# A change to a kernel

A Trainium2 kernel in raw Bass. Each change is traced through the code before it is run; then its result is given, and at the end why.

## The inputs

From the reference program:

~~~python
kernel_name = 'mk_seq_postln_d1_jaxref_r4_d54b74'
_drawn_inputs = setup_inputs
def setup_inputs(seed: int=0):
    np.random.seed(seed)
    _w = jnp.asarray
    def _L0_attn_setup():
        import jax, jax.numpy as jnp
        import numpy as np
        DIM = 256
        B, N = (8, 1024)
        EPS = 1e-06
        key = jax.random.key(seed)
        k1, k2, k3, k4 = jax.random.split(key, 4)
        x = jax.random.normal(k1, (B, N, DIM), dtype=jnp.float32)
        s = 1.0 / np.sqrt(DIM)
        W_qkv = jax.random.uniform(k2, (3 * DIM, DIM), jnp.float32, -s, s)
        W_out = jax.random.uniform(k3, (DIM, DIM), jnp.float32, -s, s)
        b_out = jax.random.uniform(k4, (DIM,), jnp.float32, -s, s)
        return {'x': x, 'W_qkv': W_qkv, 'W_out': W_out, 'b_out': b_out}
    _L0_attn_in = _L0_attn_setup()
    def _L0_ffn_setup():
        import jax, jax.numpy as jnp
        import numpy as np
        B, T, D, E, H, K = (4, 512, 256, 8, 512, 2)
        key = jax.random.key(seed)
        k0, k1, k2, k3 = jax.random.split(key, 4)
        x = jax.random.normal(k0, (B, T, D), dtype=jnp.float32)
        router_w = jax.random.normal(k1, (E, D), dtype=jnp.float32) * D ** (-0.5)
        w1 = jax.random.normal(k2, (E, D, H), dtype=jnp.float32) * D ** (-0.5)
        w2 = jax.random.normal(k3, (E, H, D), dtype=jnp.float32) * H ** (-0.5)
        return {'x': x, 'router_w': router_w, 'w1': w1, 'w2': w2}
    _L0_ffn_in = _L0_ffn_setup()
    _d = {'L0_attn_x': _L0_attn_in['x'], 'L0_attn_W_qkv': _L0_attn_in['W_qkv'], 'L0_attn_W_out': _L0_attn_in['W_out'], 'L0_attn_b_out': _L0_attn_in['b_out'], 'L0_ffn_router_w': _L0_ffn_in['router_w'], 'L0_ffn_w1': _L0_ffn_in['w1'], 'L0_ffn_w2': _L0_ffn_in['w2']}
    _x0 = _d['L0_attn_x']
    _d['L0_attn_x'] = jax.random.normal(jax.random.fold_in(jax.random.key(seed), 1), (2, 4096, 256), dtype=_x0.dtype)
    del _x0
    return _d
def setup_inputs(seed=0):
    import zlib
    import numpy as np
    out = dict(_drawn_inputs(seed))
    spreads = {}
    factors = {}
    for name, (base, spread) in spreads.items():
        noise = np.random.default_rng([zlib.crc32(name.encode()), seed]).standard_normal(out[name].shape)
        drawn = base * np.exp(spread * noise) if base else spread * noise
        out[name] = jnp.asarray(drawn.astype(out[name].dtype))
    for name, factor in factors.items():
        out[name] = (out[name] * factor).astype(out[name].dtype)
    return out
~~~

## The kernel

This version passes the check below. Parts that the changes do not touch are left out, as marked.

~~~python
import concourse.bass as bass
from concourse import mybir
from contextlib import ExitStack
def linear_attention_then_top2_experts(nc, x_in, w_qkv, w_out, b_out, router_w, w1_in, w2_in, out):
    f32, f32r, f16, bf16, i32 = mybir.dt.float32, mybir.dt.float32r, mybir.dt.float16, mybir.dt.bfloat16, mybir.dt.int32
    ALU = mybir.AluOpType
    ACT = mybir.ActivationFunctionType
    AX = mybir.AxisListType
    ds = bass.ds
    P = 128
    B, T, D = x_in.shape
    E, _, H = w1_in.shape
    DC, HC = D // P, H // P
# ... lines 14 to 20 stand in the diff
    EW = DC * 2 * H
    ROW = D + 4
    EPS, EPS_LN = 1e-6, 1e-5
    XS = 2048.0
    R_SCALE = 2.0 ** -27
    TINY = 2.0 ** -100
    FAR = float(1 << 20)
    xf = x_in.rearrange("b (n p) d -> p (b n) d", p=P)
    of = out.rearrange("b (n p) d -> p (b n) d", p=P)
    x_slots = nc.dram_tensor("x_slots", (NS * P, ROW), f32, kind="Internal").ap()
    y_rows = nc.dram_tensor("y_rows", (2 * B * T, D), f32, kind="Internal").ap()
    xs_v = x_slots.rearrange("(j p) c -> p j c", p=P)
    yr_v = y_rows.rearrange("(k n p) d -> p k n d", k=2, p=P)
    ctx = ExitStack()
    with ctx:
        def sb(name, shape, dt):
            return ctx.enter_context(nc.sbuf_tensor(name, shape, dt))
        def sem(name):
            return ctx.enter_context(nc.semaphore(name))
        X = sb("X", [P, B * NT, ROW], f32)
        XH = X[:, :, :].bitcast(f16)
        W1 = sb("W1", [P, E, DC, 2, H], f16)
        W2 = sb("W2", [P, E, HC, 2, D], f16)
        W1f = W1[:, :, :, :, :].rearrange("p e c s h -> p (e c s h)")
        W2f = W2[:, :, :, :, :].rearrange("p e c s h -> p (e c s h)")
        STG = sb("STG", [P, 2, 1024], f32)
        ST2 = [STG[:, :, :].rearrange("p k (a d) -> p (k a) d", d=D), X[:, (B * NG - 2) * GT:B * NG * GT, 0:D]]
        X1 = STG[:, :, :].rearrange("p u (t d) -> p u t d", t=GT)
        Qb = sb("Qb", [P, DC * T], f32)
        Q = Qb[:, :].rearrange("p (c t) -> p c t", c=DC)
        RQK = Qb[:, T // 2:T // 2 + 4 * D].rearrange("p (a d) -> p a d", a=4)
        RR = Qb[0:E, 3 * T // 4:3 * T // 4 + D]
        W1w, W2w = W1f.bitcast(f32), W2f.bitcast(f32)
        EWw = W1w.shape[1] // E
        RVO = W1w[:, (E - 1) * EWw:E * EWw].rearrange("p (a d) -> p a d", a=4)
# ... lines 56 to 74 left out
        XR = sb("XR", [P, B, NT, E], f32)
        ZL = sb("ZL", [P, GT, E], f32)
        MEAN = sb("MEAN", [P, NT], f32)
        VAR = sb("VAR", [P, NT], f32)
        SD = sb("SD", [P, NT], f32)
        RSTD = sb("RSTD", [P, NT], f32)
# ... lines 81 to 94 left out
        TN = NT * E
        SMALL = STW[:, 0:12 * NT].rearrange("p (k t) -> p k t", t=NT)
        MX, CM, SL, GA = SMALL[:, 0:2, :], SMALL[:, 2:4, :], SMALL[:, 4:6, :], SMALL[:, 6:12, :]
        AT = 12 * NT
        TA = STW[:, AT:AT + TN].rearrange("p (t e) -> p t e", e=E)
        TB = STW[:, AT + TN:AT + 2 * TN].rearrange("p (t e) -> p t e", e=E)
        CMP = STW[:, AT:AT + ST * E].rearrange("p (j e) -> p j e", e=E)
        assert AT + max(2 * TN, ST * E) <= GT * D
# ... lines 103 to 105 left out
        MK = sb("MK", [P, E, NT], bf16)
        ONE = sb("ONE", [P, 1], f32)
        IDX = sb("IDX", [P, B, 2, NT], i32)
        CNT = sb("CNT", [P, E], f32)
        CI = sb("CI", [P, E], i32)
        NTL = sb("NTL", [P, E], f32)
        TBI = sb("TBI", [P, E], f32)
        TBX = sb("TBX", [P, E], f32)
        OFF = sb("OFF", [P, E], f32)
        PD = sb("PD", [P, 3, E], f32)
        PIDX = sb("PIDX", [P, B, E], i32)
        SE = sb("SE", [P, E], f32)
        EIDF = sb("EIDF", [P, NS], f32)
        EID = sb("EID", [P, NS], i32)
        REV = sb("REV", [P, E], f32)
        TOK = sb("TOK", [P, B * NT], f32)
        JROW = sb("JROW", [P, ST], f32)
        PCOL = sb("PCOL", [P, 1], f32)
        MT = sb("MT", [P, 2, 2], f32)
        YID = sb("YID", [P, 8, 1], i32)
        GATE = sb("GATE", [P, 8], f32)
        cut = [0]
        def region(words):
            a = cut[0]
            cut[0] += words
            return Qb[:, a:a + words]
        XG = region(8 * ROW).rearrange("p (j c) -> p j c", j=8)
        XGH = XG.bitcast(f16)
        XTF = region(2 * DC * P).bitcast(f16).rearrange("p (u s) -> p u s", u=2)
        RL = region(2 * H).rearrange("p (u h) -> p u h", u=2)
        H32 = region(2 * H).rearrange("p (u h) -> p u h", u=2)
        HHL = region(2 * H).bitcast(f16).rearrange("p (u s h) -> p u s h", u=2, s=2)
        YS = region(4 * D).rearrange("p (j d) -> p j d", j=4)
        C6 = region(4 * 6).rearrange("p (u d) -> p u d", u=4)
        CV = region(4 * 2).rearrange("p (u d) -> p u d", u=4)
        CW = region(4 * 8).rearrange("p (u d) -> p u d", u=4)
        YG = KS[:, :, :, :].rearrange("p u t d -> p (u t d)").rearrange("p (u k d) -> p u k d", u=4, k=2)
        SF = STW[:, 0:4 * D].rearrange("p (u d) -> p u d", u=4)
        OF = STW[:, 4 * D:8 * D].rearrange("p (u d) -> p u d", u=4)
        assert cut[0] <= DC * T
# ... lines 146 to 151 stand in the diff
        s_raw, s_late, s_bias = sem("s_raw"), sem("s_late"), sem("s_bias")
        s_x = [sem(f"s_x{i}") for i in range(4)]
        s_w = [[sem(f"s_w{u}{k}") for k in range(2)] for u in range(2)]
        s_tail = sem("s_tail")
        const_done, pool_chain, setup_chain = sem("const_done"), sem("pool_chain"), sem("setup_chain")
        set_mm, set_ev = sem("set_mm"), sem("set_ev")
        xt_mm, xt_ev, xl_ev, k_mm, k_ev, q_mm, q_ev, kx_mm, b_add = (sem(n) for n in (
            "xt_mm", "xt_ev", "xl_ev", "k_mm", "k_ev", "q_mm", "q_ev", "kx_mm", "b_add"))
        m_mm, m_ev = sem("m_mm"), sem("m_ev")
        w_max, w_all, w_scale, w_scaled, w_hi, w_lo, w_step = (sem(n) for n in ("w_max", "w_all", "w_scale", "w_scaled", "w_hi", "w_lo", "w_step"))
        u_mm, z_step, x2_pair, x2_done, st_done, mv_done, var_rdy, sd_rdy, nw_step, rs_rdy, x1_rdy, hi_rdy, lo_rdy = (sem(n) for n in (
            "u_mm", "z_step", "x2_pair", "x2_done", "st_done", "mv_done", "var_rdy", "sd_rdy", "nw_step", "rs_rdy", "x1_rdy", "hi_rdy", "lo_rdy"))
        r_step, ex_in, ex_out, mask_rdy, cnt_mm, cnt_used, r_done = (sem(n) for n in (
            "r_step", "ex_in", "ex_out", "mask_rdy", "cnt_mm", "cnt_used", "r_done"))
        s_scat = [sem(f"s_scat{b}") for b in range(B)]
        s_g = [sem(f"s_g{i}") for i in range(4)]
        t_mm, t_ev, z_mm, z_ev, rt_mm, sq_ev, h_cp, h_ev, y_mm, y_ev, meta, meta_step = (sem(n) for n in (
            "t_mm", "t_ev", "z_mm", "z_ev", "rt_mm", "sq_ev", "h_cp", "h_ev", "y_mm", "y_ev", "meta", "meta_step"))
        s_y = [sem(f"s_y{i}") for i in range(4)]
        s_yg = [sem(f"s_yg{i}") for i in range(4)]
        s_o = [sem(f"s_o{i}") for i in range(4)]
        c_step, c_var, c_sd, cn_step, c_rs, c_out = (sem(n) for n in ("c_step", "c_var", "c_sd", "cn_step", "c_rs", "c_out"))
        s_yt = [sem(f"s_yt{i}") for i in range(2)]
        s_ot = [sem(f"s_ot{i}") for i in range(2)]
        yg_step, y_sum, o_mm = sem("yg_step"), sem("y_sum"), sem("o_mm")
        kap_step, b_own, zl_step, xr_done = sem("kap_step"), sem("b_own"), sem("zl_step"), sem("xr_done")
        pad_rdy, eid_rdy, y_sum0 = sem("pad_rdy"), sem("eid_rdy"), sem("y_sum0")
        block = ctx.enter_context(nc.Block())
        PAIRS = NT // 2
        GAPS = 5
        GAP_K2 = 5
        MIX = PAIRS // GAPS
        assert PAIRS == GAPS * MIX + 1
        def mixed(gi):
            return isinstance(gi, int) and NG <= gi < NG + MIX
        def pairs_of(g):
            return range(min(GAPS * g, PAIRS), min(GAPS * (g + 1), PAIRS))
        def parts_of(e, u, k):
            W, C = ((W1, DC), (W2, HC))[k]
            staged = ST2[u][:, 4 * k:4 * k + 4, :].rearrange("p (c a) d -> p c a d", c=C)
            return staged, *(W[:, ds(e, 1), :, s, :].rearrange("p o c (a d) -> p (o c) a d", d=D) for s in range(2))
        def each_group(eng, body):
            body(0, 0)
            body(1, 1)
            with eng.Fori(1, NG // 2) as i:
                for u in range(2):
                    body(i * 2 + u, u)
        @block.sync
        def _(sp):
            sp.dma_start(RQK[:, :, :], w_qkv[0:2 * D, :].rearrange("(a p) d -> p a d", p=P)).then_inc(s_raw, 16)
            sp.dma_start(RR[:, :], router_w).then_inc(s_raw, 16)
            for g in range(2):
# ... lines 204 to 219 stand in the diff
                sp.dma_start(X[:, g * GT:(g + 1) * GT, 0:D], xf[:, g * GT:(g + 1) * GT, :]).then_inc(s_x[g], 16)
            def load_x(gi):
                k = gi % 4
                sp.wait_ge(s_x[k], gi // 4 * 16)
                sp.dma_start(X[:, gi * GT:(gi + 1) * GT, 0:D], xf[:, gi * GT:(gi + 1) * GT, :]).then_inc(s_x[k], 16)
            for gi in range(4, B * NG - 2):
                load_x(gi)
            with sp.Fori(1, E // 2) as i:
                for u in range(2):
                    load_expert(i * 2 + u, u)
            sp.wait_ge(w_lo, 2 * E)
            for gi in range(B * NG - 2, B * NG):
# ... lines 232 to 241 stand in the diff
                sp.dma_start(XG[:, 2 * v:2 * v + 2, :], xs_v[:, ds(q * 2, 2), :]).then_inc(s_g[v], 16)
            for v in range(4):
                load_pair(v, v, False)
# ... lines 245 to 250 stand in the diff
                    sp.wait_ge(c_step, n * 3 - 11)
                sp.dma_start(YG[:, u, :, :], yr_v[:, :, ds(n, 1), :].rearrange("p k o d -> p k (o d)")).then_inc(s_yg[u], 16)
# ... lines 253 to 275 stand in the diff
                sp.dma_start(of[:, NT + g * GT:NT + (g + 1) * GT, :], KS[:, g % 2, :, :]).then_inc(s_ot[g % 2], 16)
            for g in range(NG):
                if g >= 2:
                    sp.wait_ge(s_yt[g % 2], 32 * (g // 2))
                for k in range(2):
                    sp.dma_start(YW[g // 4][:, g % 4, k, :, :],
                                 yr_v[:, k, NT + g * GT:NT + (g + 1) * GT, :]).then_inc(s_yt[g % 2], 16)
                if g >= 3:
                    store_group(g - 3)
            for g in range(NG - 3, NG):
                store_group(g)
            for v in range(4):
                sp.wait_ge(s_o[v], 16 * NT // 4)
            for v in range(2):
                sp.wait_ge(s_ot[v], 16 * NG // 2)
        @block.gpsimd
        def _(pool):
            nc.gpsimd.memset(ID[:], 0.0)
            nc.gpsimd.memset(UPPER[:], 1.0)
            nc.gpsimd.memset(PADROW[:], 0.0).then_inc(pool_chain, 1)
            pool.wait_ge(pool_chain, 1)
            nc.gpsimd.affine_select(out=ID[:], in_=ID[:], compare_op=ALU.not_equal, fill=1.0, base=0,
                                    pattern=[[-1, P]], channel_multiplier=1)
            nc.gpsimd.affine_select(out=UPPER[:], in_=UPPER[:], compare_op=ALU.is_gt, fill=0.0, base=0,
                                    pattern=[[1, P]], channel_multiplier=-1)
            nc.gpsimd.memset(PADROW[:, D:D + 1], FAR)
            nc.gpsimd.memset(PADROW[:, D + 1:D + 2], -1.0)
            nc.gpsimd.iota(REV[:], [[-1, E]], base=E, channel_multiplier=0, allow_small_or_imprecise_dtypes=True)
            nc.gpsimd.iota(TOK[:], [[P, B * NT]], base=0, channel_multiplier=1, allow_small_or_imprecise_dtypes=True)
            nc.gpsimd.iota(JROW[:], [[1, ST]], base=0, channel_multiplier=0, allow_small_or_imprecise_dtypes=True)
            nc.gpsimd.iota(PCOL[:], [[0, 1]], base=0, channel_multiplier=1,
                           allow_small_or_imprecise_dtypes=True).then_inc(const_done, 1)
            def add_bias(gi):
                pool.wait_ge(kx_mm, gi + 1)
                nc.gpsimd.tensor_tensor(X[:, gi * GT:(gi + 1) * GT, 0:D], X[:, gi * GT:(gi + 1) * GT, 0:D],
                                        BB[:, :].rearrange("p (o d) -> p o d", o=1).broadcast_to([P, GT, D]), ALU.add).then_inc(b_add, 1)
            for e in range(E):
                pool.wait_ge(w_max, e * 2 + 2)
                nc.gpsimd.partition_all_reduce(AMX[:, :], AM[:, :], P, bass.bass_isa.ReduceOp.absmax).then_inc(w_all, 1)
                if e >= 1:
                    add_bias(e - 1)
                for k in range(2):
                    staged, high, low = parts_of(e, e % 2, k)
                    pool.wait_ge(w_hi, 2 * e + k + 1)
                    nc.gpsimd.tensor_tensor(low, staged, high, ALU.subtract).then_inc(w_lo, 1)
            add_bias(NG - 1)
            def low_part(g):
                pool.wait_ge(hi_rdy, g + 1)
                nc.gpsimd.tensor_tensor(XH[:, g * GT:(g + 1) * GT, D:2 * D], X1[:, g % 2, :, :],
                                        XH[:, g * GT:(g + 1) * GT, 0:D], ALU.subtract).then_inc(lo_rdy, 1)
            for g in range(MIX + 1):
                for p in pairs_of(g):
                    if p % 2 == 0 and p >= 2:
                        low_part(p // 2 - 1)
                if g == MIX:
                    low_part(NG - 1)
                add_bias(NG + g)
            def scatter_tile(b, t, k):
                nc.gpsimd.indirect_dma_start(
                    out=x_slots, out_offset=bass.IndirectOffsetOnAxis(ap=IDX[:, b, k, t:t + 1], axis=0),
                    in_=X[:, t + b * NT, :], in_offset=None).then_inc(s_scat[b], 16)
            def scatter_padding(b):
                pool.wait_ge(pad_rdy, b + 1)
                for e in range(E):
                    nc.gpsimd.indirect_dma_start(
                        out=x_slots, out_offset=bass.IndirectOffsetOnAxis(ap=PIDX[:, b, e:e + 1], axis=0),
                        in_=PADROW[:, :], in_offset=None, bounds_check=NS * P - 1, oob_is_err=False).then_inc(s_scat[b], 16)
            def scatter_result(j, v):
                pool.wait_ge(y_ev, j + 1)
                nc.gpsimd.indirect_dma_start(
# ... lines 346 to 352 stand in the diff
                    scatter_tile(0, t, k)
            scatter_padding(0)
            EARLY = 14
            for j in range(EARLY):
                scatter_result(j, j % 4)
            pool.wait_ge(r_done, 2)
            scatter_padding(1)
            j = EARLY
            for t in range(NT):
                for k in range(2):
                    scatter_tile(1, t, k)
                for k in range(2 if t % 4 == 3 else 1):
                    scatter_result(j, j % 4)
# ... lines 366 to 372 stand in the diff
                    nc.gpsimd.tensor_tensor(YG[:, u, 0, :], YG[:, u, 0, :], YG[:, u, 1, :], ALU.add).then_inc(yg_step, 1)
                    pool.wait_ge(yg_step, 2 * n + 1)
                    nc.gpsimd.tensor_tensor(YG[:, u, 1, :], XH[:, n, 0:D], XH[:, n, D:2 * D], ALU.add).then_inc(yg_step, 1)
            for g in range(1, NG):
                y = YW[g // 4][:, g % 4, :, :, :]
                pool.wait_ge(s_yt[g % 2], 32 * (g // 2 + 1))
                nc.gpsimd.tensor_tensor(y[:, 0, :, :], y[:, 0, :, :], y[:, 1, :, :], ALU.add).then_inc(y_sum, 1)
        @block.tensor
        def _(pe):
            def transpose_rows(bank, rows):
                for a in range(2):
                    for c in range(DC):
                        last = nc.tensor.transpose(PS[:, bank, c * D + a * P:c * D + (a + 1) * P], rows[:, a, c * P:(c + 1) * P], ID[:])
                last.then_inc(set_mm, 1)
            pe.wait_ge(const_done, 1)
            pe.wait_ge(s_raw, 32)
            transpose_rows(6, RQK[:, 2:4, :])
            for c in range(DC):
                last = nc.tensor.transpose(PS[:, 5, c * E:(c + 1) * E], RR[:, c * P:(c + 1) * P], ID[0:E, 0:E])
            last.then_inc(set_mm, 1)
            transpose_rows(7, RQK[:, 0:2, :])
            def setup_after_0():
                pe.wait_ge(s_late, 32)
                pe.wait_ge(set_ev, 4)
                pe.wait_ge(q_ev, 2)
                for n in range(2):
                    for f in range(DC):
                        nc.tensor.matmul(PS[:, 5, n * E:(n + 1) * E], LB[:, n, f, :], RT[:, f, :],
                                         start=(f == 0), stop=(f == DC - 1))
                transpose_rows(4, RVO[:, 2:4, :])
            def setup_after_1():
                pe.wait_ge(q_ev, 4)
                for e in range(DC):
                    for f in range(DC):
                        last = nc.tensor.matmul(PS[:, 4, e * E:(e + 1) * E], RVO[:, 2 + f, e * P:(e + 1) * P], RT[:, f, :],
# ... lines 408 to 415 left out
            def transpose_x(gi, k):
                pe.wait_ge(s_x[k], 16 * (gi // 4 + 1) if isinstance(gi, int) else (gi - k) * 4 + 16)
# ... lines 418 to 435 left out
            def project(gi, u, gap=lambda k: None):
                g, first = gi % NG, gi == 0
                pe.wait_ge(xt_ev, gi * 2 + 2)
                pe.wait_ge(xl_ev, gi * 2 + 2)
                for t in range(GT):
                    if not (first and t < 2):
# ... lines 442 to 451 left out
                for m in range(DC):
                    if not first:
# ... lines 454 to 464 left out
                if not mixed(gi) and gi + 1 < B * NG:
# ... lines 466 to 530 left out
            def slots_transpose(j, v, first=False):
                if v % 2 == 0:
                    pe.wait_ge(s_g[v // 2], 16 * (j // 8 + 1) if isinstance(j, int) else (j - v) * 2 + 16)
                if not first:
# ... lines 535 to 540 left out
            def first_product(j, v, w, first=False):
                pe.wait_ge(t_ev, j + 1)
                if not first:
# ... lines 544 to 552 left out
            def relu_transpose(j, v, first=False):
                pe.wait_ge(z_ev, j + 1)
                if not first:
                    pe.wait_ge(sq_ev, j - 1)
                for c in range(HC):
                    last = nc.tensor.transpose(PS[:, 4 + v % 2, c * P:(c + 1) * P], RL[:, v % 2, c * P:(c + 1) * P], ID[:])
                last.then_inc(rt_mm, 1)
            def second_product(j, v, w, first=False):
                pe.wait_ge(h_ev, j + 1)
                if not first:
                    pe.wait_ge(y_ev, j - 1)
                n = 0
                for c in range(HC):
                    for hp, wp in THREE:
                        last = nc.tensor.matmul(PS[:, 6 + v % 2, 0:D], HHL[:, v % 2, hp, c * P:(c + 1) * P],
                                                W2f[:, ds(w + (2 * c + wp) * D, D)],
                                                start=(n == 0), stop=(n == 3 * HC - 1))
                        n += 1
                last.then_inc(y_mm, 1)
            def weights_of(first, n):
                return nc.values_load_multi_w_load_instructions(
                    EID[0:1, ds(first, n)], engines=[mybir.EngineType.PE], min_val=0, max_val=(E - 1) * EW,
                    skip_runtime_bounds_check_because="route() counts from 1 to E experts at or before each tile")[1]
            def step(s, k, w1, w2):
                known = isinstance(s, int)
                if known and s == COUNT_STEP + 1:
                    pe.wait_ge(cnt_used, 2)
                if not known or s < NS:
                    slots_transpose(s, k, first=known and s < 2)
                if not known or 0 <= s - 1 < NS:
                    first_product(s - 1, (k - 1) % 8, w1, first=known and s - 1 < 2)
                if not known or 0 <= s - 2 < NS:
                    relu_transpose(s - 2, (k - 2) % 8, first=known and s - 2 < 2)
                if known and s == COUNT_STEP:
                    pe.wait_ge(t_ev, s + 1)
                    count_slots(1)
                if not known or 0 <= s - 3 < NS:
                    second_product(s - 3, (k - 3) % 8, w2, first=known and s - 3 < 2)
            for i in range(PEEL // 8):
                first = max(8 * i - 3, 0)
# ... lines 593 to 605 stand in the diff
                    pe.wait_ge(x1_rdy, B * NG + g - 1)
                if g == 0:
                    pe.wait_ge(y_sum0, 1)
                else:
                    pe.wait_ge(y_sum, g)
                for t in range(GT):
                    n, bank = NT + g * GT + t, PS[:, 4 * (g % 2) + t, 0:D]
                    nc.tensor.matmul(bank, ID16[:], XH[:, n, 0:D], start=True, stop=False)
                    nc.tensor.matmul(bank, ID16[:], XH[:, n, D:2 * D], start=False, stop=False)
                    nc.tensor.matmul(bank, ID[:], YW[g // 4][:, g % 4, 0, t, :], start=False, stop=True).then_inc(o_mm, 1)
        @block.scalar
        def _(act):
            def sums_part(gi):
                for c in range(DC):
                    act.wait_ge(xt_mm, gi * 2 + (c + 1))
                    nc.scalar.copy(XT[:, 0, c, :], PS[:, c, :]).then_inc(xt_ev, 1)
            def expert_part(e, u, k):
                act.wait_ge(w_scale, e + 1)
                staged, high, low = parts_of(e, u, k)
                nc.scalar.activation(staged, staged, ACT.Copy, scale=SG[:, 0, k:k + 1]).then_inc(w_scaled, 1)
                act.wait_ge(w_scaled, e * 2 + (k + 1))
                nc.scalar.copy(high, staged).then_inc(w_hi, 1)
            def norm_sqrt(gi):
                act.wait_ge(var_rdy, gi + 1)
                own = slice(gi % NG * GT, (gi % NG + 1) * GT)
                nc.scalar.activation(SD[:, own], VAR[:, own], ACT.Sqrt).then_inc(sd_rdy, 1)
            def norm_x1(gi):
                u = gi % 2
                act.wait_ge(rs_rdy, gi + 1)
                if gi >= 2:
                    act.wait_ge(lo_rdy, gi - 1)
                for t in range(GT):
                    last = nc.scalar.activation(X1[:, u, t, :], X[:, gi * GT + t, 0:D],
                                                ACT.Identity, bias=NB[:, u, t:t + 1], scale=RS2[:, u, t:t + 1])
                last.then_inc(x1_rdy, 1)
# ... lines 641 to 650 left out
            with act.Fori(0, NG // 2) as i:
# ... lines 652 to 677 left out
                norm_apply(NG + g - 1)
            norm_apply(2 * NG - 1)
            def act_relu(j, v):
                act.wait_ge(z_mm, j + 1)
                if not (isinstance(j, int) and j < 2):
                    act.wait_ge(rt_mm, j - 1)
                nc.scalar.activation(RL[:, v % 2, :], PS[:, 2 + v % 2, :], ACT.Relu, scale=R_SCALE).then_inc(z_ev, 1)
            def act_square(j, v):
                act.wait_ge(rt_mm, j + 1)
                if not (isinstance(j, int) and j < 2):
                    act.wait_ge(h_ev, j - 1)
                nc.scalar.activation(H32[:, v % 2, :], PS[:, 4 + v % 2, :], ACT.Square).then_inc(sq_ev, 1)
            def act_step(s, k, pair=None):
                known = isinstance(s, int)
                if not known or 0 <= s - 1 < NS:
                    act_relu(s - 1, (k - 1) % 8)
                if not known or 0 <= s - 2 < NS:
                    act_square(s - 2, (k - 2) % 8)
                if not known or 0 <= s - 3 < NS:
                    j, v = s - 3, (k - 3) % 8
                    act.wait_ge(y_mm, j + 1)
                    if v % 2 == 0:
                        act.wait_ge(meta, j // 2 + 1 if known else pair)
                    if not (known and j < 4):
                        act.wait_ge(s_y[v % 4], 16 * (j // 4) if known else (j - v % 4) * 4)
                    nc.scalar.activation(YS[:, v % 4, :], PS[:, 6 + v % 2, 0:D], ACT.Copy, scale=GATE[:, v:v + 1]).then_inc(y_ev, 1)
            def out_sqrt(n, u):
                act.wait_ge(c_var, n + 1)
                nc.scalar.activation(CW[:, u, 1:2], CW[:, u, 0:1], ACT.Sqrt).then_inc(c_sd, 1)
            def out_apply(n, u):
                act.wait_ge(c_rs, n + 1)
                if not (isinstance(n, int) and n < 4):
                    act.wait_ge(s_o[u], 16 * (n // 4) if isinstance(n, int) else (n - u) * 4)
                nc.scalar.activation(OF[:, u, :], SF[:, u, :], ACT.Identity, bias=CW[:, u, 7:8], scale=CW[:, u, 6:7]).then_inc(c_out, 1)
            for s in range(PEEL):
# ... lines 713 to 719 stand in the diff
                for k in range(8):
                    act_step(i * 8 + k, k, pair=i * 4 + ((k - 3) // 2 + 1))
                    if k % 2 == 1:
# ... lines 723 to 733 stand in the diff
                act.wait_ge(rs_rdy, B * NG + g + 1)
                if g >= 2:
                    act.wait_ge(s_ot[u], 16 * (g // 2))
                for t in range(GT):
                    last = nc.scalar.activation(KS[:, u, t, :], PS[:, 4 * u + t, 0:D], ACT.Identity,
                                                bias=NB[:, u, t:t + 1], scale=RS2[:, u, t:t + 1])
                last.then_inc(x1_rdy, 1)
            for g in range(NG):
                norm_sqrt(B * NG + g)
                out_group(g)
        @block.vector
        def _(dve):
            V = nc.vector
            def bc(ap, shape):
                return ap.broadcast_to(shape)
            nc.vector.memset(ONESB[:], 1.0)
            nc.vector.memset(ONE[:], 1.0)
            nc.vector.memset(X[:, :, D:D + 1], 1.0)
            nc.vector.memset(X[:, :, D + 1:D + 2], 0.0)
            dve.wait_ge(const_done, 1)
            V.tensor_copy(ID16[:], ID[:]).then_inc(setup_chain, 1)
            def two(bank):
                return PS[:, bank, :].rearrange("p (c d) -> p c d", c=DC)
            def router_part(bank):
                return PS[:, bank, 0:DC * E].rearrange("p (c d) -> p c d", c=DC)
            dve.wait_ge(set_mm, 1)
            V.tensor_copy(WKR[:, 0, :, 0:D], two(6)).then_inc(setup_chain, 1)
            dve.wait_ge(setup_chain, 2)
            V.tensor_tensor(WKR[:, 1, :, 0:D], two(6), WKR[:, 0, :, 0:D], ALU.subtract).then_inc(set_ev, 1)
            dve.wait_ge(set_mm, 2)
            V.tensor_copy(WKR[:, 0, :, D:DR], router_part(5)).then_inc(setup_chain, 1)
            dve.wait_ge(setup_chain, 3)
            V.tensor_tensor(WKR[:, 1, :, D:DR], router_part(5), WKR[:, 0, :, D:DR], ALU.subtract)
            V.tensor_copy(RT[:, :, :], router_part(5)).then_inc(set_ev, 1)
            dve.wait_ge(set_mm, 3)
# ... lines 769 to 783 left out
            def expert_max(e, u, k):
                n = (32, 16)[k]
                dve.wait_ge(s_w[u][k], n * (e // 2 + 1) if isinstance(e, int) else (e - u) * (n // 2) + n)
                if k == 0 and not (isinstance(e, int) and e == 0):
                    dve.wait_ge(w_all, e)
                V.tensor_reduce(AM[:, k:k + 1], ST2[u][:, 4 * k:4 * k + 4, :], AX.XY, ALU.max, apply_absolute_value=True).then_inc(w_max, 1)
            def expert_scale(e):
# ... lines 791 to 799 left out
                if not (isinstance(e, int) and e == 0):
                    dve.wait_ge(w_hi, e * 2)
                V.tensor_scalar(SG[:, 0, :], SG[:, 1, :], 2.0 ** 14, None, ALU.mult).then_inc(w_scale, 1)
            def expert_gap(gi, u, k):
# ... lines 804 to 809 left out
                if k == 4 and isinstance(gi, int):
# ... lines 811 to 816 left out
            def sums_part(gi, u, b, gap):
                first = isinstance(gi, int) and gi < 2
                for t in range(GT):
                    dve.wait_ge(k_mm, gi * GT + (t + 1))
                    if t == 0 and not first:
# ... lines 822 to 832 left out
                if not (isinstance(gi, int) and gi == B * NG - 1):
# ... lines 834 to 924 left out
            def inverse_std(b, g, scale=XS, beside=lambda t: None):
# ... lines 926 to 939 left out
                if b < B:
# ... lines 941 to 951 left out
            TE = [P, NT, E]
# ... lines 953 to 994 left out
            def route_counts(b):
                dve.wait_ge(cnt_mm, b + 1)
                then(V.tensor_tensor_scan(flat(SI[:, :, :]), ONE[:, 0:1].broadcast_to([P, E * NT]), PS[:, 1, COUNTS], 0.0, ALU.mult, ALU.add))
                then(V.tensor_tensor(flat(SX[:, :, :]), flat(SI[:, :, :]), PS[:, 1, COUNTS], ALU.subtract))
                V.tensor_copy(SE[:, :], start_e)
                then(V.tensor_tensor(CNT[:, :], SI[:, :, NT - 1:NT].rearrange("p e o -> p (e o)"), start_e, ALU.subtract))
                V.tensor_tensor(flat(SX[:, :, :]), flat(SX[:, :, :]), PS[:, 0, COUNTS], ALU.add).then_inc(cnt_used, 1)
            def route_slots_a(b):
# ... lines 1003 to 1007 left out
                then(V.tensor_scalar(PD[:, 0, :], TBX[:, :], float(P), float(b * ST * P), ALU.mult, ALU.add))
# ... lines 1009 to 1025 left out
            def route_tables_b(b):
                then(V.tensor_tensor(CMP[:, :, :], bc(JROW[:, :].rearrange("p (j o) -> p j o", o=1), [P, ST, E]),
                                     bc(TBX[:, :].rearrange("p (o e) -> p o e", o=1), [P, ST, E]), ALU.is_ge))
                own = slice(b * ST, (b + 1) * ST)
# ... lines 1030 to 1041 left out
            def route_rows(b):
                rows = slice(b * NT, (b + 1) * NT)
# ... lines 1044 to 1097 left out
            def rows_out(j, v, first=False):
                dve.wait_ge(t_mm, j + 1)
                if not first:
                    dve.wait_ge(z_mm, j - 1)
                V.tensor_copy(XTF[:, v % 2, :], PS16[:, v % 2, 0:2 * D]).then_inc(t_ev, 1)
            def pair_meta(q, v):
                j = 2 * v
                if not (isinstance(q, int) and q < 4):
# ... lines 1106 to 1109 left out
                V.scalar_tensor_tensor(out=YID[:, j:j + 2, :].rearrange("p j o -> p (j o)"), in0=MT[:, 0, :], scalar=float(B * T),
# ... lines 1111 to 1116 left out
            def split_h(j, v, first=False):
                dve.wait_ge(sq_ev, j + 1)
                if not first:
# ... lines 1120 to 1123 left out
            def dve_step(s, k, pair=None):
                known = isinstance(s, int)
                if not known or s < NS:
                    rows_out(s, k, first=known and s < 2)
                    if k % 2 == 1:
                        pair_meta(s // 2 if known else pair, k // 2)
                if not known or 0 <= s - 2 < NS:
                    split_h(s - 2, (k - 2) % 8, first=known and s - 2 < 2)
            C_STEPS = 3
            def sum_rows(n, u):
                dve.wait_ge(yg_step, n * 2 + 2)
                if not (isinstance(n, int) and n < 4):
# ... lines 1136 to 1154 left out
                dve.wait_ge(cn_step, c + 2)
                V.tensor_tensor(w(4), w(3), w(0), ALU.mult).then_inc(cn_step, 1)
                dve.wait_ge(cn_step, c + 3)
                V.tensor_scalar(w(5), w(4), -0.5, 1.5, ALU.mult, ALU.add).then_inc(cn_step, 1)
                dve.wait_ge(cn_step, c + 4)
                V.tensor_tensor(w(6), w(2), w(5), ALU.mult).then_inc(cn_step, 1)
                dve.wait_ge(cn_step, c + 5)
                V.scalar_tensor_tensor(out=w(7), in0=w(6), scalar=-1.0, in1=CV[:, u, 0:1], op0=ALU.mult, op1=ALU.mult).then_inc(c_rs, 1)
            for s in range(PEEL):
                dve_step(s, s % 8)
                if s in (0, 1):
                    low_part(2 * NG - 2 + s)
                elif s == 2:
                    route_logits_a(1)
                elif s == 3:
                    route_logits_b(1)
                elif s in (4, 6):
                    route_choice_a(s // 2 - 2)
                elif s in (5, 7):
                    route_choice_b(1, s // 2 - 2)
                elif s == COUNT_STEP:
                    route_counts(1)
                elif s == COUNT_STEP + 1:
                    route_slots_a(1)
                elif s == COUNT_STEP + 2:
                    route_slots_b(1)
                elif s == COUNT_STEP + 3:
                    route_slots_c(1)
                elif s == COUNT_STEP + 4:
                    route_tables_a(1)
                elif s == COUNT_STEP + 5:
                    route_tables_b(1)
                elif s == COUNT_STEP + 6:
                    route_gates_a(1)
                elif s in (COUNT_STEP + 7, COUNT_STEP + 8):
# ... lines 1190 to 1206 stand in the diff
                for t in range(GT):
                    dve.wait_ge(o_mm, g * GT + t + 1)
                    last = V.bn_stats(ST6[:, u, t, :], PS[:, 4 * u + t, 0:D])
                last.then_inc(st_done, 1)
                mean_var(gi, EPS_LN * XS * XS)
            dve.wait_ge(s_yt[0], 32)
            V.tensor_tensor(YW[0][:, 0, 0, :, :], YW[0][:, 0, 0, :, :], YW[0][:, 0, 1, :, :], ALU.add).then_inc(y_sum0, 1)
            for g in range(NG):
                out_stats(g)
                inverse_std(B, g, 1.0)
_INS = ["L0_attn_x", "L0_attn_W_qkv", "L0_attn_W_out", "L0_attn_b_out", "L0_ffn_router_w", "L0_ffn_w1", "L0_ffn_w2"]
_OUTS = [((2, 4096, 256), "float32")]
def kernel(**inputs):
    import numpy as _np
    import concourse.bacc as _bacc
    from concourse import mybir as _mybir
    from concourse.bass_utils import run_bass_kernel_spmd as _run
    nc = _bacc.Bacc("TRN2", target_bir_lowering=False, num_devices=1)
    arrays, args = {}, []
    for name in _INS:
        a = _np.ascontiguousarray(inputs[name])
        arrays[f"in_{name}_dram"] = a
        args.append(nc.dram_tensor(f"in_{name}_dram", a.shape, _mybir.dt.from_np(a.dtype), kind="ExternalInput").ap())
    for i, (shape, dtype) in enumerate(_OUTS):
        args.append(nc.dram_tensor(f"out_{i}_dram", shape, _mybir.dt.from_np(_np.dtype(dtype)), kind="ExternalOutput").ap())
    linear_attention_then_top2_experts(nc, *args)
    r = _run(nc, [arrays], core_ids=[0])
    return r.results[0]["out_0_dram"]
~~~

## The check

Each version is built for the chip and then run in the instruction-level simulator with its race detector on. The run must end, and the outputs must be finite and agree with the reference within bounds. A version can fail by a data race, a semaphore race, a deadlock, NaN or inf, wrong values, a read of memory that it has not written, or a refusal by the build. The simulator fills memory that was never written with NaN and refuses most reads of bytes that still belong to an earlier tile. The race detector takes semaphore waits and drains, with what follows from them, as order. Queue order serves between TensorE's matmuls and transposes, except in the row-tile case below; on another engine it does not order a compute instruction's write after an earlier compute instruction's read, whatever the distance. It also counts as data races, when nothing orders them, two engines on one PSUM bank and 32-partition quadrant, reads included; two matmuls from different row tiles of one tiling mode into one bank and quadrant; and two Pool instructions in which different Q7 cores both read or both write the same 16 partitions, the cores being counted from each operand's start partition. A wait on an engine's compute instruction covers its earlier compute instructions. Most reads of SBUF or PSUM bytes last written under another tensor's name are refused, padding included.

## Change 1, to the kernel above

~~~diff
--- before.py
+++ after.py
@@ -14,7 +14,7 @@
     NT = T // P
     GT = 4
     NG = NT // GT
-    ST = 2 * NT + E
+    ST = 2 * NT + E - 1
     NS = B * ST
     DR = D + E
     DEN = DR
@@ -146,6 +146,8 @@
         YW = [w.bitcast(f32).rearrange("p (g k t d) -> p g k t d", g=NG // 2, k=2, t=GT) for w in (W1f, W2f)]
         PEEL = 24
         COUNT_STEP = 8
+        OUT_ROUND = ST // 8 + 2
+        assert 8 * OUT_ROUND >= ST + 8 and NS // 8 == OUT_ROUND + NT // 4 - 1
         PS = ctx.enter_context(nc.psum_tensor("PS", [P, 8, 512], f32))
         PS16 = PS[:, :, :].bitcast(f16)
         COUNTS = slice(512 - E * NT, 512)
@@ -204,16 +206,16 @@
                 sp.dma_start(X[:, g * GT:(g + 1) * GT, 0:D], xf[:, g * GT:(g + 1) * GT, :]).then_inc(s_x[g], 16)
             sp.dma_start(BCOL[:, :], b_out.rearrange("(c p) -> p c", p=P), allow_slow_non_contiguous=True).then_inc(s_bias, 16)
             sp.dma_start(BB[:, :], b_out.rearrange("(o d) -> o d", o=1).broadcast_to([P, D])).then_inc(s_bias, 16)
-            def load_expert(e, u, first=False):
-                if not first:
+            def load_expert(e, u, wait=True):
+                if wait:
                     sp.wait_ge(w_lo, 2 * e - 2)
                 for c in range(DC):
                     sp.dma_start(ST2[u][:, 2 * c:2 * c + 2, :],
                                  w1_in[ds(e, 1), c * P:(c + 1) * P, :].rearrange("o p (a d) -> p (o a) d", d=D)).then_inc(s_w[u][0], 16)
                 sp.dma_start(ST2[u][:, HC:2 * HC, :],
                              w2_in[ds(e, 1), :, :].rearrange("o (c p) h -> p (o c) h", p=P)).then_inc(s_w[u][1], 16)
-            load_expert(0, 0, True)
-            load_expert(1, 1, True)
+            load_expert(0, 0, False)
+            load_expert(1, 1, False)
             sp.dma_start(RVO[:, 0:2, :], w_qkv[2 * D:3 * D, :].rearrange("(a p) d -> p a d", p=P)).then_inc(s_late, 16)
             sp.dma_start(RVO[:, 2:4, :], w_out.rearrange("(a p) d -> p a d", p=P)).then_inc(s_late, 16)
             for g in range(2, 4):
@@ -232,10 +234,12 @@
                 load_x(gi)
             sp.wait_ge(const_done, 1)
             for b in range(B):
-                for j in range(E):
+                for j in range(E - 1):
                     sp.dma_start(xs_v[:, b * ST + 2 * NT + j, :], PADROW[:, :]).then_inc(s_tail, 16)
             sp.wait_ge(s_scat[0], 16 * (2 * NT + E))
             sp.wait_ge(u_mm, B * NT)
+            def results(n, v):
+                return 16 * len(range(v, n, 4))
             def load_pair(q, v, wait=True):
                 if wait:
                     sp.wait_ge(meta, q - 3)
@@ -245,6 +249,8 @@
             with sp.Fori(1, ST // 8) as i:
                 for v in range(4):
                     load_pair(i * 4 + v, v)
+            for q in range(ST // 8 * 4, ST // 2):
+                load_pair(q, q % 4)
             sp.wait_ge(s_scat[1], 16 * (2 * NT + E))
             def load_rows(n, u, wait=True):
                 if wait:
@@ -253,23 +259,28 @@
             def store_rows(n, u):
                 sp.wait_ge(c_out, n + 1)
                 sp.dma_start(of[:, ds(n, 1), :].rearrange("p o d -> p (o d)"), OF[:, u, :]).then_inc(s_o[u], 16)
-            Q1 = ST // 2
-            for v in range(7):
-                load_pair(Q1 + v, (Q1 + v) % 4)
+            Q8 = (OUT_ROUND - 1) * 4 + 8
+            for q in range(ST // 2, Q8 - 5):
+                load_pair(q, q % 4)
             for v in range(4):
-                sp.wait_ge(s_y[v], 16 * ST // 4)
+                sp.wait_ge(s_y[v], results(ST, v))
             for n in range(4):
                 load_rows(n, n, False)
-            load_pair(Q1 + 7, 3)
-            with sp.Fori(1, NT // 4) as i:
+            load_pair(Q8 - 5, 3)
+            def output_round(i):
                 for v in range(4):
-                    load_pair(i * 4 + (Q1 + 4 + v), v)
+                    q = i * 4 + (Q8 - 8 + v)
+                    if not isinstance(i, int) or q < NS // 2:
+                        load_pair(q, v)
                     store_rows(i * 4 + (v - 4), v)
                     load_rows(i * 4 + v, v)
+            with sp.Fori(1, NT // 4 - 1) as i:
+                output_round(i)
+            output_round(NT // 4 - 1)
             for v in range(4):
                 store_rows(NT - 4 + v, v)
             for v in range(4):
-                sp.wait_ge(s_y[v], B * 16 * ST // 4)
+                sp.wait_ge(s_y[v], results(NS, v))
             sp.wait_ge(y_mm, NS)
             def store_group(g):
                 sp.wait_ge(x1_rdy, (B * NG + g) + 1)
@@ -346,7 +357,7 @@
                     out=y_rows, out_offset=bass.IndirectOffsetOnAxis(ap=YID[:, j % 8, :], axis=0),
                     in_=YS[:, v, :], in_offset=None, bounds_check=last_row, oob_is_err=False).then_inc(s_y[v], 16)
             last_row = pool.to_reg(2 * B * T - 1)
-            pool.wait_ge(s_tail, B * E * 16)
+            pool.wait_ge(s_tail, B * (E - 1) * 16)
             pool.wait_ge(r_done, 1)
             for t in range(NT):
                 for k in range(2):
@@ -366,7 +377,7 @@
                     j += 1
             for j in range(j, NS):
                 scatter_result(j, j % 4)
-                n = (j - (ST + E - 4)) // 2
+                n = (j - (8 * OUT_ROUND - 4)) // 2
                 if j % 2 == 0 and 0 <= n < NT:
                     u = n % 4
                     pool.wait_ge(s_yg[u], 16 * (n // 4 + 1))
@@ -593,13 +604,15 @@
                 w = weights_of(first, 8 * i + 7 - first)
                 for s in range(8 * i, 8 * i + 8):
                     step(s, s % 8, w[max(s - 1, 0) - first], w[max(s - 3, 0) - first])
-            with pe.Fori(PEEL // 8, NS // 8) as i:
+            ROUNDS = NS // 8
+            with pe.Fori(PEEL // 8, ROUNDS) as i:
                 w = weights_of(i * 8 - 3, 10)
                 for k in range(8):
                     step(i * 8 + k, k, w[k + 2], w[k])
-            w = weights_of(NS - 3, 3)
-            for k in range(3):
-                step(NS + k, k, w[min(k + 2, 2)], w[k])
+            first = ROUNDS * 8 - 3
+            w = weights_of(first, NS - first)
+            for s in range(ROUNDS * 8, NS + 3):
+                step(s, s % 8, w[min(s - 1, NS - 1) - first], w[s - 3 - first])
             pe.wait_ge(y_ev, NS)
             for g in range(NG):
                 if g >= 2:
@@ -713,7 +726,7 @@
                 act_step(s, s % 8)
                 if s == COUNT_STEP:
                     gate_exp(1)
-            with act.Fori(PEEL // 8, ST // 8 + 1) as i:
+            with act.Fori(PEEL // 8, OUT_ROUND) as i:
                 for k in range(8):
                     act_step(i * 8 + k, k, pair=i * 4 + ((k - 3) // 2 + 1))
             def with_output(i, n, first=False):
@@ -723,11 +736,12 @@
                         out_sqrt(n + k // 2, k // 2)
                     elif not (first and k == 0):
                         out_apply(n + (k // 2 - 1), (k // 2 - 1) % 4)
-            with_output(ST // 8 + 1, 0, True)
-            with act.Fori(1, NT // 4) as i:
-                with_output(i + (ST // 8 + 1), i * 4)
+            with_output(OUT_ROUND, 0, True)
+            with act.Fori(1, NT // 4 - 1) as i:
+                with_output(i + OUT_ROUND, i * 4)
+            with_output(NT // 4 - 1 + OUT_ROUND, NT - 4)
             out_apply(NT - 1, 3)
-            for s in range(NS, NS + 3):
+            for s in range(8 * OUT_ROUND + 2 * NT, NS + 3):
                 act_step(s, s % 8)
             def out_group(g):
                 u = g % 2
@@ -1190,17 +1204,18 @@
                     route_gates_b(s - (COUNT_STEP + 7))
                     if s == COUNT_STEP + 8:
                         route_rows(1)
-            with dve.Fori(PEEL // 8, ST // 8 + 1) as i:
+            with dve.Fori(PEEL // 8, OUT_ROUND) as i:
                 for k in range(8):
                     dve_step(i * 8 + k, k, pair=i * 4 + k // 2)
             def with_output(i, n):
                 for k in range(8):
                     dve_step(i * 8 + k, k, pair=i * 4 + k // 2)
                     (sum_rows if k % 2 == 0 else sum_scale)(n + k // 2, k // 2)
-            with_output(ST // 8 + 1, 0)
-            with dve.Fori(1, NT // 4) as i:
-                with_output(i + (ST // 8 + 1), i * 4)
-            for s in range(NS, NS + 3):
+            with_output(OUT_ROUND, 0)
+            with dve.Fori(1, NT // 4 - 1) as i:
+                with_output(i + OUT_ROUND, i * 4)
+            with_output(NT // 4 - 1 + OUT_ROUND, NT - 4)
+            for s in range(8 * OUT_ROUND + 2 * NT, NS + 3):
                 dve_step(s, s % 8)
             def out_stats(g):
                 gi, u = B * NG + g, g % 2
~~~

### Trace

1. The hunks in order.
- `ST = 2 * NT + E - 1`: ST 72 to 71, NS 144 to 142. This resizes x_slots, EID, EIDF, JROW and CMP.
- `OUT_ROUND = ST // 8 + 2` is new, with an assert.
- `load_expert`: the flag `first` becomes `wait`, inverted.
- The padding prefill covers E-1 tiles per batch (s_tail); `results(n, v)` is new.
- SP loads the leftover pairs of batch 0 into XG (s_g).
- SP's middle section: `Q8` replaces `Q1`, the s_y thresholds change, and `output_round` has its last trip peeled.
- Pool: the s_tail threshold and the offset of `n` (s_yg, yg_step).
- PE: ROUNDS and the tail with its weights (s_g, EID).
- ACT and DVE: loop bounds, a peeled last output round, and the tail.

2. Constants: T=4096, D=256, E=8, H=512, NT=32, GT=4, NG=8, B=2, so ST=71 and NS=142. Are 71 slots enough for one batch? There are 8192 assignments over 8 experts, and the sum of ceilings is at most (8192 + 8*127)/128 = 71.9, hence 71. Enough. OUT_ROUND = 8+2 = 10. The assert gives 80 >= 79 and 142//8 = 17 == 10+8-1 = 17, so it holds. CMP shrinks.

3. `load_expert(0, 0, False)` skips the wait, as `True` did before. The calls in the Fori take the default `wait=True`, so they wait as before. The inversion is neutral.

4. Padding: rows b*71+64+j for j 0..6 give tiles 64..70 and 135..141, the last tile of x_slots included. SP issues 14 DMAs, 14*16 = 224. Pool waits `B * (E - 1) * 16` = 224. Closed.

5. Batch 0 loads. `load_pair(v, v, False)` gives q 0..3, Fori(1, 8) gives 4..31, and `range(32, 35)` gives 32..34, that is slots 0..69. Pair 35 holds slot 70 (batch 0) and slot 71 (batch 1). Is it read before batch 1 is scattered? It is loaded after `sp.wait_ge(s_scat[1], ...)`, so it is ordered. Does that wait block itself? Pool's batch 1 scatters are interleaved with results 14..53 (32 + 8 = 40 of them). Result 53 needs PE step 56, hence pair 28, which is already loaded. No cycle.

6. SP's middle section. `Q8 = (OUT_ROUND - 1) * 4 + 8` = 44. `range(ST // 2, Q8 - 5)` = 35..38. The s_y waits come next: results(71, v) = 16 times 18, 18, 18, 17. Result 70 needs `second_product(70)` in PE step 73, thus pair 36. It is loaded, and the ACT and DVE loops run through step 79 without output work. These waits pass. Rows 0..3 are loaded, then pair 39 with v=3. Slots 0..79 are now requested.

7. Round i=1: q = 4 + 36 + v = 40..43, in the order `load_pair(40, 0)`, `store_rows(0, 0)`, `load_rows(4, 0)`, `load_pair(41, 1)`. The numbering is contiguous and the ring index is right (40 % 4 = 0). The version before loaded 36..42, then 43, and began its rounds at 44, so the lead over the stores has shrunk by four pairs. Is the shorter lead enough for `store_rows(0)`, which waits `c_out >= 1`?

8. What produces c_out 1: `out_apply(0, 0)` in ACT's `with_output(10, 0, True)`. The printed loop is `for k in range(8): act_step(i * 8 + k, k, ...)`, then for odd k `out_sqrt`, otherwise `out_apply` unless first and k == 0. So out_apply(0) comes at k=2, after `act_step(82, 2)`. That step calls `act_relu(81, 1)`, which waits `z_mm >= 82`.

9. z_mm 82 comes from PE's `first_product(81)`, which stands in `step(82, 2)` after `slots_transpose(82, 2)`. Here v=2 is even, so PE waits s_g[1] at (82-2)*2+16 = 176, eleven increments. s_g[1] is raised by pairs 1, 5, ..., 37 (ten, value 160) and eleventh by pair 41. SP issues pair 41 only after store_rows(0) passes.

10. Could another path release c_out first? Pool handles n=0 at j = 8*10-4 = 76. y_ev 77 comes in ACT step 79, and PE step 79 has pair 39, so yg_step 2 arrives. DVE runs sum_rows(0) after step 80 and sum_scale(0) after step 81, with pair 40 present. ACT does out_sqrt(0) after step 81, which needs z_mm 81 from PE step 81; pair 40 covers it. Everything reaches out_apply(0) except act_step(82), which precedes it in ACT's stream. Only out_apply increments c_out. The cycle is SP store_rows(0) -> ACT act_step(82) -> PE slots_transpose(82) -> SP pair 41. Nothing breaks it, on any schedule.

11. Does the end show the same miscount? The peeled call i=7 loads q = 64..67. NS//2 = 71 asks for 68, 69 and 70 too, and no later line loads them; the guard `q < NS // 2` never fires. PE's tail step 136 waits s_g[0] >= 16*18 = 288, while pairs 0, 4, ..., 64 give 17*16 = 272. A second hang, reached only if the first did not stop the run.

12. Remaining places.
- PE tail: first = 133, nine weights, s 136..144, with w[s-3-133] from 0 to 8 and w[min(s-1,141)-133] from 2 to 8. In range. The last loop trip i=16 reads EID 125..134, also in range.
- ACT and DVE: rounds 10..17 cover steps 80..143 and the tail covers 144. The peeled trip passes integers, so the NS guards apply: pair_meta is skipped past slot 141.
- Pool: n runs from 0 at j=76 to 31 at j=138, below 142. Final s_y: results(142, v) = 16 times 36, 36, 35, 35, which matches j % 4.

13. Slot capacity, padding, tail indices and thresholds are consistent. The fault is Q8, four pairs too low for OUT_ROUND = 10. The forecast is a stop with SP waiting on c_out >= 1, ACT on z_mm >= 82 and PE on s_g[1] >= 176. No bad value or unordered access was found ahead of it.

Verdict before the run: it deadlocks (chance of passing: 3 in 100).

### Result

The version deadlocked.

~~~text
DeadlockException: Deadlock detected!
simulate(): machine quiescent with 5 timeline(s) still parked — deadlock:
  Core 0: SP waits for ACT, ACT waits for PE, PE waits for SP.
  The program has branches, so an instruction said to be still to come may never run.
  Core 0: SP is stuck at I-10270 (FusedRegOps, just before kernel.py:261): c_out (Sem190) is 0 and must be >= 1. ACT I-6982 (Activation, kernel.py:724) would add 1, but comes 6 instructions after I-6973, where ACT is stuck; 11 more instructions would add to it.
  Core 0: ACT is stuck at I-6973 (EventSemaphore, just before kernel.py:697): z_mm (Sem163) is 81 and must be >= 82. PE I-4788 (Matmult, kernel.py:559) adds 1 on each pass of its loop, and PE is stuck in that loop at I-4961; 14 more instructions would add to it.
  Core 0: PE is stuck at I-4961 (EventSemaphore, just before kernel.py:549): s_g1 (Sem158) is 160 and must be >= 176. SP I-285 (DMACopy, kernel.py:246) would add 16, but comes 7 instructions after I-10270, where SP is stuck; 1 more instruction would add to it.
  Core 0: PL is stuck at I-1159 (DMACopy, kernel.py:356): y_ev (Sem170) is 79 and must be >= 80. ACT I-6980 (Activation, kernel.py:716) would add 1, but comes 5 instructions after I-6973, where ACT is stuck; 22 more instructions would add to it.
  Core 0: DVE is stuck at I-9333 (EventSemaphore, just before kernel.py:1116): t_mm (Sem161) is 82 and must be >= 83. PE I-4756 (Matmult, kernel.py:549) adds 1 on each pass of its loop, and PE is stuck in that loop at I-4961; 13 more instructions would add to it.
~~~

## Trying a fix

Steps 7 to 10 found the stop and step 11 its tail twin: SP holds c_out 0 of 1, ACT z_mm 81 of 82, PE s_g1 160 of 176. The repair must raise `Q8` from 44 to 48, which restores the lead and the last pairs together.

~~~diff
--- before.py
+++ after.py
@@ -260,5 +260,5 @@
                 sp.wait_ge(c_out, n + 1)
                 sp.dma_start(of[:, ds(n, 1), :].rearrange("p o d -> p (o d)"), OF[:, u, :]).then_inc(s_o[u], 16)
-            Q8 = (OUT_ROUND - 1) * 4 + 8
+            Q8 = OUT_ROUND * 4 + 8
             for q in range(ST // 2, Q8 - 5):
                 load_pair(q, q % 4)
~~~

With Q8 = 48, pairs 35 to 43 precede the output rounds, so pair 41 is present for PE step 82. Rounds 1 to 6 load 44 to 67, and the peeled round loads 68 to 70 while the guard drops 71, giving PE's tail its 18 increments. The new risk is a wait on meta too early: pairs 42 and 43 need DVE steps 77 and 79, both before output work. A fault in the never-reached tail remains possible but less likely. Chance of passing: 88 in 100.

The patched version passed the check.

The run confirms that `Q8 = OUT_ROUND * 4 + 8` removes the ring and lets the tail finish; the patched version was not run on a chip. The try's count for meta rested on left-out lines of `pair_meta`, where `meta` is incremented; the printed waits on `meta` fit one increment per pair. The patch cures the fault. It changes only which pairs are loaded at which point, so the waits stay, the peeled rounds and the 71 tiles are kept, and nothing is given up. The offsets at the uses of `Q8` could be raised by four instead.

## Why change 1 failed

The rule comes from the code: a wait must not precede, on its own queue, the load that its producer needs. Before the change, ST = 72 was a multiple of 8, so `Q1 = ST // 2` tied the first round's pairs to the round at which ACT and DVE began output work. With ST = 71 that tie is carried by `OUT_ROUND` alone. A chip would hang too (not run): the Trainium skill's page "Debugging Trainium Hangs" lists unsatisfiable semaphore waits as a cause.

The trace in hindsight. Step 9 decided it and holds: the increment that PE awaits stands behind `store_rows(0, 0)` on SP's own queue. Step 10 rested partly on left-out lines of `sum_rows` and `sum_scale`; DVE parked at t_mm >= 83, past step 81, supports it. Step 11 recounts correctly, though its hang was never reached in a run. The patched version lacks that fault: its last trip loads 68, 69 and 70, and the guard skips 71. The deadlock does not itself settle steps 2 and 12, but the patched version keeps the same ST, OUT_ROUND and tail lines and passes.

To carry over. When a software pipeline's slot count changes and one queue both loads inputs and waits to store outputs, recompute from the consumers' step numbers which load must precede the first store wait, and check that the last trip reaches the last pair.
